# A change to a kernel

A Trainium2 kernel in raw Bass. Each change is traced through the code before it is run; then its result is given, and at the end why.

## The inputs

The reference program's inputs, by name, type and shape:

~~~text
x: float32 [32, 32, 512]
ctx_768: float32 [32, 257, 384]
mask_BxS_bk0: bool [32, 32]
L0_xattn_Wq: float32 [512, 512]
L0_xattn_Wkv: float32 [1024, 384]
L0_attn_Wq: float32 [512, 1024]
L0_attn_bq: float32 [1024]
L0_attn_Wk: float32 [512, 1024]
L0_attn_bk: float32 [1024]
L0_attn_Wv: float32 [512, 1024]
L0_attn_bv: float32 [1024]
L0_attn_Wb: float32 [512, 16]
L0_attn_bb: float32 [16]
L0_attn_Wfd: float32 [512, 16]
L0_attn_bfd: float32 [16]
L0_attn_fast_decay_bias: float32 [16]
L0_attn_Wsd: float32 [512, 16]
L0_attn_bsd: float32 [16]
L0_attn_slow_decay_bias: float32 [16]
L0_attn_Wfg: float32 [512, 16]
L0_attn_bfg: float32 [16]
L0_attn_Wsg: float32 [512, 16]
L0_attn_bsg: float32 [16]
L0_attn_Wg: float32 [512, 1024]
L0_attn_bg: float32 [1024]
L0_attn_onorm_w: float32 [64]
L0_attn_Wo: float32 [1024, 512]
L0_attn_bo: float32 [512]
L0_attn_resonance_flux: float32 []
L0_ffn_router_w: float32 [512, 8]
L0_ffn_gate_proj: float32 [8, 512, 1408]
L0_ffn_up_proj: float32 [8, 512, 1408]
L0_ffn_down_proj: float32 [8, 1408, 512]
~~~

## The kernel

This version passes the check below. Parts that the changes do not touch are left out, as marked.

~~~python
from contextlib import ExitStack, contextmanager
import concourse.bass as bass
from concourse import mybir
F32 = mybir.dt.float32
F32R = mybir.dt.float32r
U8 = mybir.dt.uint8
I32 = mybir.dt.int32
ALU = mybir.AluOpType
ACT = mybir.ActivationFunctionType
AX = mybir.AxisListType
P = 128
B, N, C = 32, 32, 512
TOK = B * N
NT = TOK // P
BT = P // N
KC = C // P
M, CY = 257, 384
KY = CY // P
HX, DX = 16, 32
HG = P // DX
H, DK = 16, 64
# ... lines 22 to 30 stand in the diff
RING = 4
NB = -(-F // BLK)
TILES = (2 * TOK + E * (P - 1)) // P
NG = 5
EPS = 1e-5
@contextmanager
def cleared_semaphores(nc):
    made = []
    def sem(name):
        made.append(nc.alloc_semaphore(name))
        return made[-1]
# ... lines 42 to 44 left out
class Chain:
    def __init__(self, eng, sem):
        self.eng, self.sem, self.n, self.base = eng, sem, 0, 0
    def link(self, ins):
        self.n += 1
        ins.then_inc(self.sem, 1)
        self.eng.wait_ge(self.sem, self.base + self.n)
def layer_norm(nc, tag, x_nat, xnT, ident, psum, row_scale=None, residual_T=None, before=None, after=None, xn=None):
    with ExitStack() as ctx:
        sb = lambda name, shape: ctx.enter_context(nc.sbuf_tensor(tag + name, shape, F32))
        sem = lambda name: ctx.enter_context(nc.semaphore(tag + name))
        stats, mv = sb("stats", [P, NT, 6]), sb("mv", [P, NT, 2])
        var, std, rs = sb("var", [P, NT]), sb("std", [P, NT]), sb("rs", [P, NT])
        xn = xn if xn is not None else sb("xn", [P, NT, C])
        own, added, res_ready, var_ready, std_ready = sem("own"), sem("added"), sem("res"), sem("varr"), sem("stdr")
        xn_ready, tr_done, copied = sem("xnr"), sem("tr"), sem("cp")
        b = before or {}
        with nc.Block() as block:
            @block.sync
            def _(sp):
# ... lines 65 to 67 left out
            def _(pool):
# ... lines 69 to 71 left out
            def _(dve):
                ch = Chain(dve, own)
                if "vector" in b:
                    b["vector"](dve, ch)
                for t in range(NT):
                    if residual_T is not None:
                        dve.wait_ge(res_ready, t + 1)
                        nc.vector.tensor_tensor(x_nat[:, t, :], x_nat[:, t, :], psum[2 + t % 2], ALU.add).then_inc(added, 1)
                        dve.wait_ge(added, t + 1)
                    ins = nc.vector.bn_stats(stats[:, t, :], x_nat[:, t, :])
                ch.link(ins)
                for t in range(NT):
                    ins = nc.vector.bn_aggr(mv[:, t, :], stats[:, t, :])
# ... lines 85 to 94 left out
            def _(act):
# ... lines 96 to 102 left out
            def _(pe):
# ... lines 104 to 123 left out
def cross_attention(nc, d, ps, ident, x_nat, xnT, mask_scale):
    with ExitStack() as ctx:
        sb = lambda name, shape: ctx.enter_context(nc.sbuf_tensor(name, shape, F32))
        sem = lambda name: ctx.enter_context(nc.semaphore(name))
# ... lines 128 to 171 left out
        with nc.Block() as block:
            @block.tensor
            def _(pe):
                for i in range(2 * KC):
                    c, hf = i % KC, i // KC
# ... lines 177 to 192 left out
        sb = lambda name, shape: ctx.enter_context(nc.sbuf_tensor(name, shape, F32))
        sem = ctx.enter_context(cleared_semaphores(nc))
# ... lines 195 to 208 left out
        t_done, t_copied, o_done, o_taken, qb_done = sem("t_done"), sem("t_copied"), sem("o_done"), sem("o_taken"), sem("qb_done")
# ... lines 210 to 348 left out
def project(nc, d, ps, ident, xnT, v_nat):
    with ExitStack() as ctx:
        sb = lambda name, shape: ctx.enter_context(nc.sbuf_tensor(name, shape, F32))
        sem = lambda name: ctx.enter_context(nc.semaphore(name))
# ... lines 353 to 364 left out
        zeroed, consts, bias_done = sem("g_zeroed"), sem("p_consts"), sem("g_bias_done")
        pj_done, pj_used, sq_done, qq_mm, qq_used = sem("pj_done"), sem("pj_used"), sem("sq_done"), sem("qq_mm"), sem("qq_used")
# ... lines 367 to 372 left out
        with nc.Block() as block:
            @block.sync
            def _(sp):
# ... lines 376 to 400 left out
            def _(pool):
# ... lines 402 to 410 left out
            def _(pe):
                for hf in range(2):
                    cols = slice(hf * HALF, (hf + 1) * HALF)
# ... lines 414 to 437 left out
                    for t in range(hf * TH, (hf + 1) * TH):
                        tc = tile_cols(t)
                        for j in range(PAIRS):
# ... lines 441 to 445 left out
                            if j < 4:
                                for i in range(2):
                                    for a in range(2):
                                        rows = slice(a * DK, (a + 1) * DK)
                                        mm = pe.matmul(bank[a][:, i * 2 * P:(i + 1) * 2 * P], kqT[rows, 2 * j + i, 0, tc],
                                                       kqT[rows, 2 * j + i, :, tc], start=True, stop=True)
                            elif j < 6:
                                for i in range(4):
                                    for a in range(2):
                                        rows, c = slice(a * DK, (a + 1) * DK), (j - 4) * 4 + i
# ... lines 456 to 461 left out
            def take_pair(eng, copy, a, t, j):
# ... lines 463 to 468 left out
                if j == 6:
                    copy(v_nat[:, t, a * 512:(a + 1) * 512], bank).then_inc(used, 1)
                    return
                for b in range(BT):
                    rows = slice(b * N, (b + 1) * N)
# ... lines 474 to 479 left out
                    ins = copy(dst, src)
                ins.then_inc(used, 1)
            @block.vector
            def _(dve):
                dve.wait_ge(w_in[3], 16 * (2 * NG + 2))
                nc.vector.tensor_tensor(g_bias[:, :], g_bias[:, :], g_bias2[:, :], ALU.add).then_inc(bias_done, 1)
                for hf in range(2):
                    for c in range(HC):
                        dve.wait_ge(pj_used, hf * JOBS + HC + c + 1)
                        if hf * HC + c >= 2:
                            dve.wait_ge(qq_mm, hf * HC + c - 1)
                        nc.vector.tensor_tensor(q_sq[c % 2][:, :], kqT[:, c, 1, :], kqT[:, c, 1, :], ALU.mult).then_inc(sq_done, 1)
                    dve.wait_ge(qq_mm, (hf + 1) * HC)
                    nc.vector.tensor_copy(qq[:, hf * HALF:(hf + 1) * HALF], ps[6][0:H, :]).then_inc(qq_used, 1)
                    for t in range(hf * TH, (hf + 1) * TH):
# ... lines 495 to 497 left out
            def _(act):
                for hf in range(2):
                    cols = slice(hf * HALF, (hf + 1) * HALF)
                    if hf:
                        act.wait_ge(pair_done, hf * TH * PAIRS)
                    n = hf * JOBS
                    for part in (0, 1, 3, 2):
                        for c in range(HC if part < 3 else 1):
                            act.wait_ge(pj_done, n + 1)
                            if part == 3:
                                act.wait_ge(bias_done, 1)
                                nc.scalar.activation(gates[:, cols], ps[PJ_BANK[n % 3]][0:NG * H, :], ACT.Sigmoid,
                                                     bias=g_bias[:, 0:1]).then_inc(pj_used, 1)
                            else:
                                dst = vT[:, c, :] if part == 2 else kqT[:, c, part, :]
                                nc.scalar.activation(dst, ps[PJ_BANK[n % 3]], ACT.Silu,
                                                     bias=bias[:, part, c:c + 1]).then_inc(pj_used, 1)
                            n += 1
# ... lines 516 to 555 stand in the diff
            return ap.to_broadcast([P] + shape)
        with nc.Block() as block:
            @block.sync
            def _(sp):
# ... lines 560 to 711 stand in the diff
        sem = lambda name: ctx.enter_context(nc.semaphore(name))
        wg, wo = sb("wg", [P, KC, H * DK]), sb("wo", [P, HC, C])
# ... lines 714 to 729 stand in the diff
                sp.dma_start(wg[:, :, :], d["Wg"].rearrange("(k p) n -> p k n", p=P)).then_inc(w_in, 16)
                sp.dma_start(bg[:, :], d["bg"]).then_inc(w_in, 16)
                sp.dma_start(wo[:, :, :], d["Wo"].rearrange("(c p) n -> p c n", p=P)).then_inc(w_in, 16)
# ... lines 733 to 752 stand in the diff
                for a in range(2):
                    nc.gpsimd.memset(same_head[a * DK:(a + 1) * DK, a * DK:(a + 1) * DK], 1.0).then_inc(consts, 1)
            @block.tensor
            def _(pe):
                pe.wait_ge(w_in, 96)
                for n in range(2 * HC):
                    c, hf = n % HC, n // HC
                    if n >= 4:
                        pe.wait_ge(g_used, n - 3)
                    for k in range(KC):
                        mm = pe.matmul(ps[n % 4], wg[:, k, c * P:(c + 1) * P], xnT[:, k, hf * HALF:(hf + 1) * HALF],
                                       start=(k == 0), stop=(k == KC - 1))
                    mm.then_inc(g_done, 1)
                pe.wait_ge(g_used, 2 * HC)
# ... lines 767 to 793 stand in the diff
                        pe.matmul(ps[i], same_head[:, :], o_sq[:, 4 * i:4 * i + 4, :].rearrange("p c n -> p (c n)"),
                                  start=True, stop=True).then_inc(ss_done, 1)
                    pe.wait_ge(normed, t + 1)
                    for c in range(HC):
                        mm = pe.matmul(ps[2], o_g[:, c, :], wo[:, c, :], start=(c == 0), stop=(c == HC - 1))
                    mm.then_inc(y_done, 1)
            @block.scalar
            def _(act):
                act.wait_ge(w_in, 96)
                for n in range(2 * HC):
                    c, hf = n % HC, n // HC
                    act.wait_ge(g_done, n + 1)
# ... lines 806 to 814 stand in the diff
                    for a in range(2):
                        for i in range(2):
                            rows = slice(a * DK, (a + 1) * DK)
                            nc.scalar.activation(o_sq[rows, 4 * i:4 * i + 4, :].rearrange("p c n -> p (c n)"),
                                                 ps[4 + 2 * a + i][rows, :], ACT.Square).then_inc(o_squared, 1)
                    for i in range(2):
# ... lines 821 to 823 left out
                        nc.scalar.activation(o_rms[:, 4 * i:4 * i + 4, :].rearrange("p c n -> p (c n)"), ps[i], ACT.Sqrt,
                                             scale=1.0 / DK, bias=eps[:, 0:1]).then_inc(rms_done, 1)
            @block.vector
            def _(dve):
                dve.wait_ge(w_in, 96)
                dve.wait_ge(g_used, 2 * HC)
                for t in range(NT):
                    nc.vector.tensor_tensor(x_nat[:, t, :], x_nat[:, t, :], bo[:, :], ALU.add).then_inc(x_bias, 1)
                    dve.wait_ge(o_done, t + 1)
                    if t:
                        dve.wait_ge(y_done, t)
                    for a in range(2):
                        for i in range(2):
                            rows = slice(a * DK, (a + 1) * DK)
                            dve.wait_ge(o_squared, 4 * t + 2 * a + i + 1)
                            nc.vector.tensor_tensor(o_g[rows, 4 * i:4 * i + 4, :],
                                                    ps[4 + 2 * a + i][rows, :].rearrange("p (c n) -> p c n", c=4),
                                                    gT[rows, 4 * i:4 * i + 4, t * P:(t + 1) * P], ALU.mult).then_inc(o_gated, 1)
# ... lines 842 to 844 left out
                    dve.wait_ge(o_gated, 4 * (t + 1))
                    nc.vector.scalar_tensor_tensor(o_g[:, :, :], o_rms[:, :, :], w_norm[:, 0:1], o_g[:, :, :],
                                                   ALU.mult, ALU.mult).then_inc(normed, 1)
# ... lines 848 to 862 stand in the diff
        sb = lambda name, shape: ctx.enter_context(nc.sbuf_tensor(name, shape, F32))
        sem = lambda name: ctx.enter_context(nc.semaphore(name))
        router = sb("router", [P, KC, E])
        order = sb("order", [P, E])
        before_m, ones_m = sb("before_m", [P, P]), sb("ones_m", [P, P])
        lower8, steps, tile_no = sb("lower8", [P, E, E]), sb("steps", [P, NT]), sb("tile_no", [P, TILES])
# ... lines 869 to 872 left out
        spread, earlier, count = sb("spread", [P, NT, E, NT]), sb("earlier", [P, NT, E]), sb("count", [P, E])
        over, tiles, cube, start = sb("over", [P, E, NT]), sb("tiles", [P, E]), sb("cube", [P, E, E]), sb("start", [P, E])
        pos, picked = sb("pos", [P, NT, E]), sb("picked", [P, NT, E])
        slot_f, seen, which = sb("slot_f", [P, 2, NT]), sb("seen", [P, TILES, E - 1]), sb("which", [P, TILES])
        changed = sb("changed", [P, TILES])
        w_in, consts, scored, own, shifted, exp_done = sem("rt_in"), sem("rt_consts"), sem("scored"), sem("rt_own"), sem("shifted"), sem("rt_exp")
        counted, ranked, slots_ready, scattered = sem("counted"), sem("ranked"), sem("slots_ready"), sem("scattered")
        wide = lambda ap: ap[:, :, None].to_broadcast([P, NT, E])
        N_CONSTS = 4 + E + NT + (E - 1) + TILES
        with nc.Block() as block:
            @block.sync
            def _(sp):
                sp.dma_start(router[:, :, :], d["router_w"].rearrange("(k p) e -> p k e", p=P)).then_inc(w_in, 16)
            @block.gpsimd
            def _(pool):
# ... lines 888 to 902 left out
                for r in range(2):
                    for t in range(NT):
                        nc.gpsimd.indirect_dma_start(
                            out=d["x_slots"], out_offset=bass.IndirectOffsetOnAxis(ap=slot[:, r * NT + t:r * NT + t + 1], axis=0),
                            in_=xn3[:, t, :], in_offset=None).then_inc(scattered, 16)
                pool.wait_ge(scattered, 16 * 2 * NT)
            @block.tensor
            def _(pe):
# ... lines 911 to 921 left out
            def _(act):
# ... lines 923 to 925 left out
            def _(dve):
                link = Chain(dve, own).link
                tt, red = nc.vector.tensor_tensor, nc.vector.tensor_reduce
# ... lines 929 to 974 left out
def experts(nc, d, ps, ident, x_nat, slot, slot_w, tile_expert, out):
    with ExitStack() as ctx:
        sb = lambda name, shape, dt=F32: ctx.enter_context(nc.sbuf_tensor(name, shape, dt))
        sem = lambda name: ctx.enter_context(nc.semaphore(name))
# ... lines 979 to 994 left out
        summed, stored = sem("summed"), sem("stored")
# ... lines 996 to 999 left out
        with nc.Block() as block:
            @block.sync
            def _(sp):
# ... lines 1003 to 1090 left out
            def _(act):
# ... lines 1092 to 1145 left out
            def _(pool):
# ... lines 1147 to 1163 left out
            def _(dve):
                def split_x(s):
                    dve.wait_ge(xh_done, s + 1)
                    nc.vector.tensor_tensor(xl[s % 2][:, :, :].rearrange("p k n -> p (k n)"), ps[X_BANK],
                                            xh[s % 2][:, :, :].rearrange("p k n -> p (k n)").bitcast(F32),
                                            ALU.subtract).then_inc(xl_done, 1)
                def split_gate_up(n):
# ... lines 1171 to 1174 left out
                    nc.vector.tensor_tensor(gl[n % RING][:, :, :, 0:bw].rearrange("p k a f -> p (k a) f"),
                                            w_gu[:, :, :, b * BLK:b * BLK + bw].rearrange("p k a f -> p (k a) f"),
                                            gh[n % RING][:, :, :, 0:bw].rearrange("p k a f -> p (k a) f").bitcast(F32),
                                            ALU.subtract).then_inc(gl_done, 1)
# ... lines 1179 to 1181 left out
                for n in range(STEPS + 1):
# ... lines 1183 to 1191 left out
                    if n:
# ... lines 1193 to 1197 left out
                        nc.vector.tensor_tensor(hl[m % 2][:, 0:bw // P, :].rearrange("p c n -> p (c n)"),
                                                ps[H_BANK + m % 2][:, 0:bw],
                                                hh[m % 2][:, 0:bw // P, :].rearrange("p c n -> p (c n)").bitcast(F32),
                                                ALU.subtract).then_inc(hl_done, 1)
                    if n % NB == 2 and n // NB + 1 < TILES:
                        split_x(n // NB + 1)
                for t in range(NT):
                    dve.wait_ge(y_in[t], 32)
                    for r in range(2):
                        nc.vector.scalar_tensor_tensor(x_nat[:, t, :], yg[r][t][:, :], slot_w[:, r, t:t + 1], x_nat[:, t, :],
                                                       ALU.mult, ALU.add).then_inc(summed, 1)
                        dve.wait_ge(summed, 2 * t + r + 1)
def perceiver_layer(nc, d, out):
    with ExitStack() as ctx:
        sb = lambda name, shape, dt=F32: ctx.enter_context(nc.sbuf_tensor(name, shape, dt))
        ps = [ctx.enter_context(nc.psum_tensor(f"bank{i}", [P, 512], F32))[:, :] for i in range(8)]
        ident = sb("ident", [P, P])
        x_nat = sb("x_nat", [P, NT, C])
        mask_scale = sb("mask_scale", [P, NT])
        weight = sb("weight", [P, NT, E])
# ... lines 1218 to 1227 stand in the diff
    import concourse.bacc as bacc
    from concourse.bass_utils import run_bass_kernel_spmd as run
    a = {k: np.asarray(v) for k, v in inputs.items()}
    lay = np.ascontiguousarray
    arrays = {
        "x": lay(a["x"].reshape(TOK, C)),
# ... lines 1234 to 1241 left out
    for name in ("bq", "bk", "bv", "bg"):
        arrays[name] = lay(a["L0_attn_" + name].reshape(HC, P).T)
    for name in ("bb", "bfd", "bsd", "bfg", "bsg", "fast_decay_bias", "slow_decay_bias", "onorm_w"):
        arrays[name] = lay(a["L0_attn_" + name].reshape(-1, 1))
    arrays["bo"] = lay(a["L0_attn_bo"].reshape(1, C))
# ... lines 1247 to 1250 left out
    d = {k: nc.dram_tensor("in_" + k, v.shape, mybir.dt.from_np(v.dtype), kind="ExternalInput").ap()
         for k, v in arrays.items()}
    for name, shape in SCRATCH.items():
# ... lines 1254 to 1258 left out
~~~

## The check

Each version is built for the chip and then run in the instruction-level simulator with its race detector on. The run must end, and the outputs must be finite and agree with the reference within bounds. A version can fail by a data race, a semaphore race, a deadlock, NaN or inf, wrong values, a read of memory that it has not written, or a refusal by the build. The simulator fills memory that was never written with NaN and refuses most reads of bytes that still belong to an earlier tile.

## Change 1, to the kernel above

~~~diff
--- before.py
+++ after.py
@@ -22,9 +22,13 @@
 HC = H * DK // P
 HALF = TOK // 2
 TH = HALF // P
-BH = B // 2
-SG = BH * H // P
+SG = B * H // P
 BS = P // H
+W = 8
+NZ = 10
+PSI = 8
+PROD = 2 * SG * sum(W * min(x + W, N - 1) for x in range(0, N, W))
+CAP_SCALE = 1.0 / DK ** 2
 E, F = 8, 1408
 FC = F // P
 BLK = 256
@@ -516,40 +520,34 @@
                     for t in range(hf * TH, (hf + 1) * TH):
                         for j in range(PAIRS):
                             take_pair(act, nc.scalar.copy, 1, t, j)
-def recurrence(nc, d, hf):
+def recurrence(nc, d):
     with ExitStack() as ctx:
-        sb = lambda name, shape: ctx.enter_context(nc.sbuf_tensor(f"{name}_{hf}", shape, F32))
-        sem = lambda name: ctx.enter_context(nc.semaphore(f"{name}_{hf}"))
+        sb = lambda name, shape: ctx.enter_context(nc.sbuf_tensor(name, shape, F32))
+        sem = lambda name: ctx.enter_context(nc.semaphore(name))
         G = sb("r_gram", [P, SG, N, 3, N])
         gt = sb("r_gates", [P, SG, NG + 1, N])
-        kk = sb("r_kk", [P, SG, N, N, 2])
-        coef = sb("r_coef", [P, SG, N, 2 * N])
-        outw = sb("r_outw", [P, SG, 2 * N, N])
-        prod = sb("r_prod", [P, 2 * SG, N, 2 * N])
+        bk = sb("r_bk", [P, SG, N, N])
+        outw = sb("r_outw", [P, SG, N, N])
+        prod, q_prod = sb("r_prod", [P, PROD]), sb("r_qprod", [P, SG * N * N // 4])
         rkq, inv = sb("r_rkq", [P, SG, 2, N]), sb("r_inv", [P, SG, 2, N])
-        neg_beta = sb("r_nbeta", [P, SG, N])
-        cf = sb("r_cf", [P, SG, N, 9])
-        kap, tmp = sb("r_kap", [P, SG, N]), sb("r_tmp", [P, SG, N])
+        bk2, rho, kap, tmp = sb("r_bk2", [P, SG, N]), sb("r_rho", [P, SG, N]), sb("r_kap", [P, SG, N]), sb("r_tmp", [P, SG, N])
+        cf = prod[:, 0:SG * N * NZ].rearrange("p (s t k) -> p s t k", s=SG, t=N)
+        mix, wz = sb("r_mix", [P, 3, NZ]), sb("r_wz", [P, SG, N, 3, NZ])
         rf = sb("r_rf", [P, 1])
-        blank = sb("r_blank", [P, C]) if hf == 0 else None
-        mix = sb("r_mix", [P, 3, 9])
-        wz = sb("r_wz", [P, SG, N, 3, 9])
-        z = sb("r_z", [P, SG, 9])
-        phi = sb("r_phi", [P, SG, 2, 2 * N])
-        psi = [sb(f"r_psi{i}", [P, SG, 2, 2 * N]) for i in range(2)]
-        y = sb("r_y", [P, SG, 2, 2 * N])
-        pred = sb("r_pred", [P, 2 * SG, N])
-        vp = sb("r_vp", [P, 2 * SG, N])
-        dots = sb("r_dots", [P, SG, 3, N])
-        zz, n2 = sb("r_zz", [P, SG, 3, 9]), sb("r_n2", [P, SG, 3])
-        nm, root, c2 = sb("r_nm", [P, SG, 2]), sb("r_root", [P, SG, 2]), sb("r_c2", [P, SG, 3])
-        cap = [sb(f"r_cap{i}", [P, SG, 2]) for i in range(2)]
-        cd = sb("r_cd", [P, SG, 2])
-        cg, outs, outsum = sb("r_cg", [P, SG, 2]), sb("r_outs", [P, SG, 2, 2 * N]), sb("r_outsum", [P, SG, 2 * N])
-        loaded, own, pool_own, sq_ready, sq_done, nm_ready, root_ready = (
-            sem("r_loaded"), sem("r_own"), sem("r_pool"), sem("r_sqr"), sem("r_sqd"), sem("r_nmr"), sem("r_rootr"))
-        psi_ready, out_done, stored, zeroed, coef_ready = sem("r_psir"), sem("r_outd"), sem("r_stored"), sem("r_zeroed"), sem("r_coefr")
-        blanked, blank_out = sem("r_blanked"), sem("r_blank_out")
+        half_low = sb("r_half_low", [P, W, W])
+        blank = outw[:, 0, 0:C // N, :].rearrange("p j t -> p (j t)")
+        z, zz, n2 = sb("r_z", [P, NZ, SG]), sb("r_zz", [P, SG, 3, NZ]), sb("r_n2", [P, 3, SG])
+        phi, pr, vp = sb("r_phi", [P, 2, SG, N]), sb("r_pr", [P, 2, SG, N]), sb("r_vp", [P, 2, SG, N])
+        dots = sb("r_dots", [P, 2, 2, SG, N])
+        psi = [sb(f"r_psi{i}", [P, 2, SG, N]) for i in range(PSI)]
+        cap = [sb(f"r_cap{i}", [P, 2, SG]) for i in range(PSI)]
+        nm, root = sb("r_nm", [P, 2, SG]), sb("r_root", [P, 2, SG])
+        cd, cdd = sb("r_cd", [P, 2, SG]), sb("r_cdd", [P, 3, SG])
+        cg, outs, outsum = sb("r_cg", [P, 2, SG]), sb("r_outs", [P, 2, SG, N]), sb("r_outsum", [P, SG, N])
+        loaded, own, zeroed, masked, sq_ready, sq_done = (sem("r_loaded"), sem("r_own"), sem("r_zeroed"), sem("r_masked"),
+                                                          sem("r_sqr"), sem("r_sqd"))
+        bk_ready, q_own, psi_ready, out_done, stored = sem("r_bkr"), sem("r_qown"), sem("r_psir"), sem("r_outd"), sem("r_stored")
+        nm_ready, root_ready, blank_out = sem("r_nmr"), sem("r_rootr"), sem("r_blank_out")
         LOADS = 2 * SG * BS + 1
         POOL_STEPS = 4
         def bc(ap, shape):
@@ -560,152 +558,168 @@
                 sp.dma_start(rf[:, :], d["rf"].to_broadcast([P, 1])).then_inc(loaded, 16)
                 for s in range(SG):
                     for i in range(BS):
-                        b = (hf * SG + s) * BS + i
+                        b = s * BS + i
                         rows = slice(i * H, (i + 1) * H)
                         sp.dma_start(G[rows, s, :, :, :].rearrange("h i e n -> h i (e n)"),
                                      d["gram"][b * N:(b + 1) * N, :].rearrange("i (h e) -> h i e", h=H)).then_inc(loaded, 16)
                         sp.dma_start(gt[rows, s, :, :],
                                      d["gates"].rearrange("(g h) t -> h g t", h=H)[:, :, b * N:(b + 1) * N]).then_inc(loaded, 16)
-                if hf == 0:
-                    sp.wait_ge(blanked, 1)
-                    sp.dma_start(d["x_slots"].rearrange("(s p) c -> p s c", p=P),
-                                 blank[:, None, :].to_broadcast([P, TILES, C])).then_inc(blank_out, 16)
-                    sp.wait_ge(blank_out, 16)
-                sp.wait_ge(coef_ready, 1)
+                sp.wait_ge(zeroed, 3)
+                sp.dma_start(d["x_slots"].rearrange("(s p) c -> p s c", p=P),
+                             blank[:, None, :].to_broadcast([P, TILES, C])).then_inc(blank_out, 16)
+                sp.wait_ge(blank_out, 16)
                 sp.wait_ge(out_done, N * POOL_STEPS)
                 for s in range(SG):
-                    seq = slice((hf * SG + s) * P, (hf * SG + s + 1) * P)
-                    sp.dma_start(d["coef"][seq, :], coef[:, s, :, :].rearrange("p j m -> p (j m)")).then_inc(stored, 16)
-                    sp.dma_start(d["outw"][seq, :], outw[:, s, :, :].rearrange("p m t -> p (m t)")).then_inc(stored, 16)
-                sp.wait_ge(stored, 32 * SG)
+                    sp.dma_start(d["outw"][s * P:(s + 1) * P, :], outw[:, s, :, :].rearrange("p j t -> p (j t)")).then_inc(stored, 16)
+                sp.wait_ge(stored, 16 * SG)
             @block.gpsimd
             def _(pool):
-                nc.gpsimd.memset(coef[:, :, :, :], 0.0).then_inc(zeroed, 1)
+                nc.gpsimd.memset(half_low[:, :, :], 0.0).then_inc(masked, 1)
+                nc.gpsimd.memset(z[:, 0:NZ - 1, :], 0.0).then_inc(zeroed, 1)
+                nc.gpsimd.memset(z[:, NZ - 1:NZ, :], 1.0).then_inc(zeroed, 1)
+                pool.wait_ge(masked, 1)
+                for x in range(W):
+                    if x:
+                        nc.gpsimd.memset(half_low[:, x, 0:x], 1.0).then_inc(masked, 1)
+                    nc.gpsimd.memset(half_low[:, x, x:x + 1], 0.5).then_inc(masked, 1)
                 nc.gpsimd.memset(outw[:, :, :, :], 0.0).then_inc(zeroed, 1)
-                nc.gpsimd.memset(z[:, :, 0:8], 0.0).then_inc(zeroed, 1)
-                nc.gpsimd.memset(z[:, :, 8:9], 1.0).then_inc(zeroed, 1)
-                nc.gpsimd.memset(phi[:, :, :, :], 0.0).then_inc(zeroed, 1)
-                if hf == 0:
-                    nc.gpsimd.memset(blank[:, :], 0.0).then_inc(blanked, 1)
-                pool.wait_ge(zeroed, 5)
-                nc.gpsimd.memset(phi[:, :, 0, 0:2 * N:2], 1.0).then_inc(zeroed, 1)
-                nc.gpsimd.memset(phi[:, :, 1, 1:2 * N:2], 1.0).then_inc(zeroed, 1)
+                q_link = Chain(pool, q_own).link
+                pool.wait_ge(loaded, 16 * LOADS)
+                pool.wait_ge(bk_ready, 1)
+                for i in range(N - 1, 0, -1):
+                    n = N - i
+                    part = q_prod[:, 0:SG * i * n].rearrange("p (s j t) -> p s j t", s=SG, j=i)
+                    q_link(nc.gpsimd.tensor_tensor(part, bc(bk[:, :, i, 0:i][:, :, :, None], [SG, i, n]),
+                                                   bc(G[:, :, i, 1, i:N][:, :, None, :], [SG, i, n]), ALU.mult))
+                    q_link(nc.gpsimd.tensor_tensor(G[:, :, 0:i, 1, i:N], G[:, :, 0:i, 1, i:N], part, ALU.subtract))
+                pool.wait_ge(zeroed, 3)
+                pool.wait_ge(blank_out, 16)
                 for t in range(N):
-                    m = 2 * (t + 1)
+                    u, m, n = t % PSI, t + 1, t * POOL_STEPS
                     pool.wait_ge(psi_ready, t + 1)
-                    n = t * POOL_STEPS
-                    nc.gpsimd.tensor_tensor(cg[:, :, :], cap[t % 2][:, :, :], gt[:, :, 3:5, t], ALU.mult).then_inc(out_done, 1)
+                    nc.gpsimd.tensor_tensor(cg[:, :, :], cap[u][:, :, :], gt[:, :, 3:5, t].rearrange("p s e -> p e s"),
+                                            ALU.mult).then_inc(out_done, 1)
                     pool.wait_ge(out_done, n + 1)
-                    nc.gpsimd.tensor_tensor(outs[:, :, :, 0:m], psi[t % 2][:, :, :, 0:m], bc(cg[:, :, :, None], [SG, 2, m]),
+                    nc.gpsimd.tensor_tensor(outs[:, :, :, 0:m], psi[u][:, :, :, 0:m], bc(cg[:, :, :, None], [2, SG, m]),
                                             ALU.mult).then_inc(out_done, 1)
                     pool.wait_ge(out_done, n + 2)
-                    nc.gpsimd.tensor_tensor(outsum[:, :, 0:m], outs[:, :, 0, 0:m], outs[:, :, 1, 0:m], ALU.add).then_inc(out_done, 1)
+                    nc.gpsimd.tensor_tensor(outsum[:, :, 0:m], outs[:, 0, :, 0:m], outs[:, 1, :, 0:m], ALU.add).then_inc(out_done, 1)
                     pool.wait_ge(out_done, n + 3)
-                    nc.gpsimd.tensor_tensor(outw[:, :, 0:m, t].rearrange("p s (i k) -> p s i k", k=2),
-                                            outsum[:, :, 0:m].rearrange("p s (i k) -> p s i k", k=2),
-                                            bc(G[:, :, 0:t + 1, 1, t][:, :, :, None], [SG, t + 1, 2]), ALU.mult).then_inc(out_done, 1)
+                    nc.gpsimd.tensor_tensor(outw[:, :, 0:m, t], outsum[:, :, 0:m], G[:, :, 0:m, 1, t], ALU.mult).then_inc(out_done, 1)
             @block.scalar
             def _(act):
                 act.wait_ge(sq_ready, 1)
                 nc.scalar.activation(inv[:, :, :, :], rkq[:, :, :, :], ACT.Sqrt).then_inc(sq_done, 1)
                 for t in range(N):
                     act.wait_ge(nm_ready, t + 1)
-                    nc.scalar.activation(root[:, :, :], nm[:, :, :], ACT.Sqrt, scale=1.0 / DK ** 2).then_inc(root_ready, 1)
+                    nc.scalar.activation(root[:, :, :], nm[:, :, :], ACT.Sqrt).then_inc(root_ready, 1)
             @block.vector
             def _(dve):
-                ch = Chain(dve, own)
-                link = ch.link
+                link = Chain(dve, own).link
                 tt, ts, red = nc.vector.tensor_tensor, nc.vector.tensor_scalar, nc.vector.tensor_reduce
+                stt = nc.vector.scalar_tensor_tensor
                 Gf = G[:, :, :, :, :].rearrange("p s i e n -> p s (i e n)")
                 diag = lambda e: Gf[:, :, e * N:e * N + (N - 1) * (3 * N + 1) + 1:3 * N + 1]
+                beta, rk, rq = gt[:, :, 0, :], rkq[:, :, 0, :], rkq[:, :, 1, :]
                 dve.wait_ge(loaded, 16 * LOADS)
-                dve.wait_ge(zeroed, 7)
                 ts(rkq[:, :, 0, :], diag(0), 1e-6, None, ALU.add)
                 ts(rkq[:, :, 1, :], gt[:, :, NG, :], 1e-6, None, ALU.add).then_inc(sq_ready, 1)
                 rf1 = rf[:, 0:1]
-                ts(mix[:, 0, 2:3], rf1, 0.0, 1.0, ALU.mult, ALU.add)
-                ts(mix[:, 2, 4:5], rf1, 0.0, 1.0, ALU.mult, ALU.add)
-                ts(mix[:, 0, 3:4], rf1, 2.0, None, ALU.mult)
-                ts(mix[:, 2, 3:4], rf1, 2.0, None, ALU.mult)
-                ts(mix[:, 1, 2:3], rf1, 1.0, None, ALU.mult)
-                ts(mix[:, 1, 4:5], rf1, 1.0, None, ALU.mult)
-                tt(mix[:, 0, 4:5], rf1, rf1, ALU.mult)
-                tt(mix[:, 2, 2:3], rf1, rf1, ALU.mult)
-                link(ts(mix[:, 1, 3:4], rf1, rf1, 1.0, ALU.mult, ALU.add))
-                nc.vector.tensor_copy(mix[:, :, 5:8], mix[:, :, 2:5])
-                red(mix[:, :, 8:9], mix[:, :, 2:5], AX.X, ALU.add)
-                nc.vector.scalar_tensor_tensor(mix[:, :, 0], mix[:, :, 2], 2.0, mix[:, :, 3], ALU.mult, ALU.add)
-                link(nc.vector.scalar_tensor_tensor(mix[:, :, 1], mix[:, :, 4], 2.0, mix[:, :, 3], ALU.mult, ALU.add))
+                ts(mix[:, 0, 6:7], rf1, 0.0, 1.0, ALU.mult, ALU.add)
+                ts(mix[:, 2, 8:9], rf1, 0.0, 1.0, ALU.mult, ALU.add)
+                ts(mix[:, 0, 7:8], rf1, 2.0, None, ALU.mult)
+                ts(mix[:, 2, 7:8], rf1, 2.0, None, ALU.mult)
+                ts(mix[:, 1, 6:7], rf1, 1.0, None, ALU.mult)
+                ts(mix[:, 1, 8:9], rf1, 1.0, None, ALU.mult)
+                tt(mix[:, 0, 8:9], rf1, rf1, ALU.mult)
+                tt(mix[:, 2, 6:7], rf1, rf1, ALU.mult)
+                link(ts(mix[:, 1, 7:8], rf1, rf1, 1.0, ALU.mult, ALU.add))
+                red(mix[:, :, 9:10], mix[:, :, 6:9], AX.X, ALU.add)
+                ts(mix[:, :, 2:6:3], mix[:, :, 6:9:2], 2.0, None, ALU.mult)
+                nc.vector.tensor_copy(mix[:, :, 3], mix[:, :, 7])
+                nc.vector.tensor_copy(mix[:, :, 4], mix[:, :, 7])
+                link(stt(mix[:, :, 0], mix[:, :, 6], 2.0, mix[:, :, 7], ALU.mult, ALU.add))
+                link(stt(mix[:, :, 1], mix[:, :, 8], 2.0, mix[:, :, 7], ALU.mult, ALU.add))
+                ts(mix[:, :, 0:6], mix[:, :, 0:6], CAP_SCALE, None, ALU.mult)
+                link(ts(mix[:, :, 9:10], mix[:, :, 9:10], CAP_SCALE, None, ALU.mult))
                 dve.wait_ge(sq_done, 1)
                 link(nc.vector.reciprocal(rkq[:, :, :, :], inv[:, :, :, :]))
+                link(tt(rho[:, :, :], beta, rk, ALU.mult))
+                link(tt(bk2[:, :, :], rho[:, :, :], rk, ALU.mult))
+                for x in range(0, N, W):
+                    ins = tt(bk[:, :, x:x + W, 0:x + W], G[:, :, x:x + W, 0, 0:x + W], bc(bk2[:, :, x:x + W, None], [SG, W, x + W]), ALU.mult)
+                ins.then_inc(bk_ready, 1)
+                link(tt(kap[:, :, :], bk2[:, :, :], beta, ALU.mult))
+                link(tt(kap[:, :, :], kap[:, :, :], diag(0), ALU.mult))
+                tt(cf[:, :, :, 9], kap[:, :, :], diag(2), ALU.mult)
+                link(tt(tmp[:, :, :], beta, kap[:, :, :], ALU.subtract))
+                for x in range(2):
+                    link(tt(cf[:, :, :, x], tmp[:, :, :], rk, ALU.mult))
+                link(stt(tmp[:, :, :], beta, -2.0, kap[:, :, :], ALU.mult, ALU.add))
+                link(tt(tmp[:, :, :], tmp[:, :, :], rk, ALU.mult))
+                link(tt(tmp[:, :, :], tmp[:, :, :], rk, ALU.mult))
+                nc.vector.tensor_copy(cf[:, :, :, 2:6], bc(tmp[:, :, :, None], [SG, N, 4]))
+                for x in range(6, 9):
+                    ts(cf[:, :, :, x], beta, 0.0, 1.0, ALU.mult, ALU.add)
+                for x in range(2):
+                    nc.vector.tensor_copy(phi[:, x, :, :], rho[:, :, :])
+                    link(tt(gt[:, :, 3 + x, :], gt[:, :, 3 + x, :], rq, ALU.mult))
+                dve.wait_ge(masked, 2 * W)
+                for x in range(0, N, W):
+                    vv = G[:, :, x:x + W, 2, x:x + W]
+                    tt(vv, vv, bc(half_low[:, None, :, :], [SG, W, W]), ALU.mult)
                 for s in range(SG):
-                    kkq = G[:, s, :, 0:2, :]
-                    link(tt(kkq, kkq, bc(rkq[:, s, None, :, :], [N, 2, N]), ALU.mult))
-                    link(tt(kkq.rearrange("p i e n -> p i (e n)"), kkq.rearrange("p i e n -> p i (e n)"),
-                            bc(rkq[:, s, 0, :, None], [N, 2 * N]), ALU.mult))
-                    tt_last = nc.vector.tensor_copy(kk[:, s, :, :, :], bc(G[:, s, :, 0, :][:, :, :, None], [N, N, 2]))
-                beta = gt[:, :, 0, :]
-                link(tt(kap[:, :, :], beta, beta, ALU.mult))
-                link(tt(kap[:, :, :], kap[:, :, :], diag(0), ALU.mult))
-                ts(neg_beta[:, :, :], beta, -1.0, None, ALU.mult)
-                tt(cf[:, :, :, 0], beta, kap[:, :, :], ALU.subtract)
-                tt(cf[:, :, :, 1], beta, kap[:, :, :], ALU.subtract)
-                for i in range(2, 5):
-                    for s in range(SG):
-                        nc.vector.scalar_tensor_tensor(cf[:, s, :, i], beta[:, s, :], -2.0, kap[:, s, :], ALU.mult, ALU.add)
-                fd, sd = gt[:, :, 1, :], gt[:, :, 2, :]
-                tt(cf[:, :, :, 5], fd, fd, ALU.mult)
-                tt(cf[:, :, :, 6], fd, sd, ALU.mult)
-                tt(cf[:, :, :, 7], sd, sd, ALU.mult)
-                link(tt(cf[:, :, :, 8], kap[:, :, :], diag(2), ALU.mult))
-                for s in range(SG):
-                    ins = tt(wz[:, s, :, :, :], bc(cf[:, s, :, None, :], [N, 3, 9]), bc(mix[:, None, :, :], [N, 3, 9]), ALU.mult)
+                    ins = tt(wz[:, s, :, :, :], bc(cf[:, s, :, None, :], [N, 3, NZ]), bc(mix[:, None, :, :], [N, 3, NZ]), ALU.mult)
                 link(ins)
+                dve.wait_ge(bk_ready, 1)
+                for i in range(N - 2, 0, -1):
+                    n = N - 1 - i
+                    part = prod[:, 0:SG * i * n].rearrange("p (s j t) -> p s j t", s=SG, j=i)
+                    link(tt(part, bc(bk[:, :, i, 0:i][:, :, :, None], [SG, i, n]),
+                            bc(G[:, :, i, 0, i + 1:N][:, :, None, :], [SG, i, n]), ALU.mult))
+                    link(tt(G[:, :, 0:i, 0, i + 1:N], G[:, :, 0:i, 0, i + 1:N], part, ALU.subtract))
+                dve.wait_ge(zeroed, 2)
                 for t in range(N):
-                    m = 2 * t
+                    u, m = t % PSI, t + 1
                     if t:
-                        link(tt(y[:, :, :, 0:m], phi[:, :, :, 0:m],
-                                bc(kk[:, :, t, 0:t, :].rearrange("p s i k -> p s (i k)")[:, :, None, :], [SG, 2, m]), ALU.mult))
-                        for st in range(2):
-                            ins = tt(prod[:, st::2, 0:t, 0:m], coef[:, :, 0:t, 0:m],
-                                     bc(y[:, :, st, None, 0:m], [SG, t, m]), ALU.mult)
+                        link(tt(pr[:, :, :, 0:t], phi[:, :, :, 0:t], bc(G[:, None, :, 0:t, 0, t], [2, SG, t]), ALU.mult))
+                        rows = [(x, min(x + W, m), min(x + W, t)) for x in range(0, m, W)]
+                        parts, at = [], 0
+                        for lo, hi, cols in rows:
+                            size = 2 * SG * (hi - lo) * cols
+                            parts.append(prod[:, at:at + size].rearrange("p (a s i j) -> p a s i j", a=2, s=SG, i=hi - lo))
+                            at += size
+                        for (lo, hi, cols), part in zip(rows, parts):
+                            for a in range(2):
+                                ins = tt(part[:, a], G[:, :, lo:hi, 2, 0:cols],
+                                         bc(pr[:, a, :, None, 0:cols], [SG, hi - lo, cols]), ALU.mult)
                         link(ins)
-                        link(red(pred[:, :, 0:t], prod[:, :, 0:t, 0:m], AX.X, ALU.add))
-                        for st in range(2):
-                            ins = tt(prod[:, st::2, 0:t + 1, 0:t], G[:, :, 0:t + 1, 2, 0:t],
-                                     bc(pred[:, st::2, None, 0:t], [SG, t + 1, t]), ALU.mult)
-                        link(tt(coef[:, :, 0:t, m:m + 2].rearrange("p s j k -> p s k j"),
-                                pred[:, :, 0:t].rearrange("p (s k) j -> p s k j", k=2),
-                                bc(neg_beta[:, :, t][:, :, None, None], [SG, 2, t]), ALU.mult))
-                        link(red(vp[:, :, 0:t + 1], prod[:, :, 0:t + 1, 0:t], AX.X, ALU.add))
-                    ins = nc.vector.tensor_copy(coef[:, :, t, m:m + 2], bc(beta[:, :, t][:, :, None], [SG, 2]))
-                    if t == N - 1:
-                        ins.then_inc(coef_ready, 1)
-                    if t:
-                        nc.vector.tensor_copy(z[:, :, 0:2], vp[:, :, t].rearrange("p (s k) -> p s k", k=2))
-                        vpv = vp[:, :, 0:t].rearrange("p (s k) j -> p s k j", k=2)
-                        tt(dots[:, :, 0:2, 0:t], vpv, bc(pred[:, 0::2, None, 0:t], [SG, 2, t]), ALU.mult)
-                        link(tt(dots[:, :, 2, 0:t], vp[:, 1::2, 0:t], pred[:, 1::2, 0:t], ALU.mult))
-                        link(red(z[:, :, 2:5], dots[:, :, :, 0:t], AX.X, ALU.add))
-                    link(tt(zz[:, :, :, :], wz[:, :, t, :, :], bc(z[:, :, None, :], [SG, 3, 9]), ALU.mult))
-                    link(red(n2[:, :, :], zz[:, :, :, :], AX.X, ALU.add))
-                    ts(nm[:, :, :], n2[:, :, 0:3:2], 0.0, None, ALU.max).then_inc(nm_ready, 1)
-                    if t >= 2:
-                        dve.wait_ge(out_done, (t - 1) * POOL_STEPS)
-                    u = t % 2
-                    w = m + 2
-                    nc.vector.scalar_tensor_tensor(psi[u][:, :, 0, 0:w], phi[:, :, 1, 0:w], rf1, phi[:, :, 0, 0:w], ALU.mult, ALU.add)
-                    nc.vector.scalar_tensor_tensor(psi[u][:, :, 1, 0:w], phi[:, :, 0, 0:w], rf1, phi[:, :, 1, 0:w], ALU.mult, ALU.add)
+                        for (lo, hi, cols), part in zip(rows, parts):
+                            ins = red(vp[:, :, :, lo:hi].rearrange("p a s i -> p (a s) i"),
+                                      part.rearrange("p a s i j -> p (a s) i j"), AX.X, ALU.add)
+                        link(ins)
+                        nc.vector.tensor_copy(z[:, 0:2, :], vp[:, :, :, t])
+                        for a in range(2):
+                            ins = tt(dots[:, a, :, :, 0:t], vp[:, :, :, 0:t], bc(pr[:, a, None, :, 0:t], [2, SG, t]), ALU.mult)
+                        link(ins)
+                        link(red(z[:, 2:6, :], dots[:, :, :, :, 0:t].rearrange("p a b s t -> p (a b) s t"), AX.X, ALU.add))
+                    link(tt(zz[:, :, :, :], wz[:, :, t, :, :], bc(z[:, :, :].rearrange("p k s -> p s k")[:, :, None, :], [SG, 3, NZ]), ALU.mult))
+                    link(red(n2[:, :, :].rearrange("p r s -> p s r"), zz[:, :, :, :], AX.X, ALU.add))
+                    if t >= PSI:
+                        dve.wait_ge(out_done, (t - PSI + 1) * POOL_STEPS)
+                    ts(nm[:, :, :], n2[:, 0:3:2, :], 0.0, None, ALU.max).then_inc(nm_ready, 1)
+                    stt(psi[u][:, 0, :, 0:m], phi[:, 1, :, 0:m], rf1, phi[:, 0, :, 0:m], ALU.mult, ALU.add)
+                    stt(psi[u][:, 1, :, 0:m], phi[:, 0, :, 0:m], rf1, phi[:, 1, :, 0:m], ALU.mult, ALU.add)
                     dve.wait_ge(root_ready, t + 1)
                     link(ts(root[:, :, :], root[:, :, :], 1.0, None, ALU.max))
                     nc.vector.reciprocal(cap[u][:, :, :], root[:, :, :]).then_inc(psi_ready, 1)
                     dve.wait_ge(psi_ready, t + 1)
                     if t < N - 1:
-                        tt(c2[:, :, 0:2], cap[u][:, :, :], bc(cap[u][:, :, 0:1], [SG, 2]), ALU.mult)
-                        tt(c2[:, :, 2:3], cap[u][:, :, 1:2], cap[u][:, :, 1:2], ALU.mult)
-                        link(tt(cd[:, :, :], cap[u][:, :, :], gt[:, :, 1:3, t + 1], ALU.mult))
-                        tt(z[:, :, 5:8], n2[:, :, :], c2[:, :, :], ALU.mult)
-                        link(tt(phi[:, :, :, 0:w], psi[u][:, :, :, 0:w], bc(cd[:, :, :, None], [SG, 2, w]), ALU.mult))
+                        link(tt(cd[:, :, :], cap[u][:, :, :], gt[:, :, 1:3, t + 1].rearrange("p s e -> p e s"), ALU.mult))
+                        tt(cdd[:, 0:2, :], cd[:, :, :], bc(cd[:, 0:1, :], [2, SG]), ALU.mult)
+                        link(tt(cdd[:, 2:3, :], cd[:, 1:2, :], cd[:, 1:2, :], ALU.mult))
+                        tt(z[:, 6:9, :], n2[:, :, :], cdd[:, :, :], ALU.mult)
+                        link(tt(phi[:, :, :, 0:m], psi[u][:, :, :, 0:m], bc(cd[:, :, :, None], [2, SG, m]), ALU.mult))
 def outputs(nc, d, ps, x_nat, xnT, v_nat):
     with ExitStack() as ctx:
         sb = lambda name, shape: ctx.enter_context(nc.sbuf_tensor(name, shape, F32))
@@ -714,16 +728,14 @@
         bg, w_norm, bo, eps = sb("bg", [P, HC]), sb("w_norm", [P, 1]), sb("bo", [P, C]), sb("o_eps", [P, 1])
         same_head = sb("same_head", [P, P])
         gT = sb("gT", [P, HC, TOK])
-        coef = [sb(f"o_coef{s}", [P, H, 2 * N]) for s in range(2)]
-        outw = [sb(f"o_outw{s}", [P, BT, HC, N]) for s in range(2)]
-        u = sb("o_u", [P, BT, 512])
+        outw = [sb(f"o_outw{s}", [P, H, P]) for s in range(2)]
         o_sq, o_g, o_rms = sb("o_sq", [P, HC, P]), sb("o_g", [P, HC, P]), sb("o_rms", [P, HC, P])
         w_in, t_in = sem("ow_in"), [sem(f"ot_in{s}") for s in range(2)]
         consts, g_done, g_used = sem("o_consts"), sem("g_done"), sem("g_used")
-        u_done, u_copied, o_done, o_squared, o_gated = sem("u_done"), sem("u_copied"), sem("oo_done"), sem("o_squared"), sem("o_gated")
+        o_done, o_squared, o_gated = sem("oo_done"), sem("o_squared"), sem("o_gated")
         ss_done, rms_done, inv_done, normed, y_done, y_used = (sem("ss_done"), sem("rms_done"), sem("oinv_done"), sem("normed"),
                                                                sem("y_done"), sem("y_used"))
-        x_bias = sem("x_bias")
+        x_bias, blocks_zero = sem("x_bias"), sem("blocks_zero")
         with nc.Block() as block:
             @block.sync
             def _(sp):
@@ -733,20 +745,19 @@
                 for a in range(2):
                     sp.dma_start(w_norm[a * DK:(a + 1) * DK, :], d["onorm_w"]).then_inc(w_in, 16)
                 sp.dma_start(bo[:, :], d["bo"].to_broadcast([P, C])).then_inc(w_in, 16)
+                sp.wait_ge(blocks_zero, 2)
                 for t in range(NT):
                     s = t % 2
                     if t >= 2:
                         sp.wait_ge(o_done, t - 1)
                     for i in range(BT):
                         b = t * BT + i
-                        sp.dma_start(coef[s][i * N:(i + 1) * N, :, :],
-                                     d["coef"][b * H:(b + 1) * H, :].rearrange("h (j m) -> j h m", j=N)).then_inc(t_in[s], 16)
-                        for a in range(2):
-                            sp.dma_start(outw[s][a * DK:(a + 1) * DK, i, :, :],
-                                         d["outw"][b * H:(b + 1) * H, :].rearrange("(c a) (m t) -> a m c t", a=2, t=N)[a]
-                                         ).then_inc(t_in[s], 16)
+                        sp.dma_start(outw[s][i * N:(i + 1) * N, :, i * N:(i + 1) * N],
+                                     d["outw"][b * H:(b + 1) * H, :].rearrange("h (j t) -> j h t", j=N)).then_inc(t_in[s], 16)
             @block.gpsimd
             def _(pool):
+                for s in range(2):
+                    nc.gpsimd.memset(outw[s][:, :, :], 0.0).then_inc(blocks_zero, 1)
                 nc.gpsimd.memset(same_head[:, :], 0.0).then_inc(consts, 1)
                 nc.gpsimd.memset(eps[:, :], EPS).then_inc(consts, 1)
                 pool.wait_ge(consts, 2)
@@ -767,27 +778,15 @@
                 pe.wait_ge(consts, 4)
                 for t in range(NT):
                     s = t % 2
-                    pe.wait_ge(t_in[s], 16 * 3 * BT * (t // 2 + 1))
+                    pe.wait_ge(t_in[s], 16 * BT * (t // 2 + 1))
                     if t:
                         pe.wait_ge(y_used, t)
-                    for h in range(H):
-                        for i in range(BT):
-                            rows = slice(i * N, (i + 1) * N)
-                            a, c = h % 2, h // 2
-                            mm = pe.matmul(ps[i][a * DK:(a + 1) * DK, c * DK:(c + 1) * DK], coef[s][rows, h, :],
-                                           v_nat[rows, t, h * DK:(h + 1) * DK], start=True, stop=True)
-                    mm.then_inc(u_done, 1)
-                    pe.wait_ge(u_copied, BT * (t + 1))
-                    if t:
                         pe.wait_ge(o_gated, 4 * t)
                         pe.wait_ge(o_squared, 4 * t)
-                    for i in range(BT):
-                        for c in range(HC):
-                            for a in range(2):
-                                rows = slice(a * DK, (a + 1) * DK)
-                                col = (c % 4) * P + i * N
-                                mm = pe.matmul(ps[4 + 2 * a + c // 4][rows, col:col + N], u[rows, i, c * DK:(c + 1) * DK],
-                                               outw[s][rows, i, c, :], start=True, stop=True)
+                    for h in range(H):
+                        a, c = h % 2, h // 2
+                        mm = pe.matmul(ps[4 + 2 * a + c // 4][a * DK:(a + 1) * DK, (c % 4) * P:(c % 4 + 1) * P],
+                                       v_nat[:, t, h * DK:(h + 1) * DK], outw[s][:, h, :], start=True, stop=True)
                     mm.then_inc(o_done, 1)
                     pe.wait_ge(o_squared, 4 * (t + 1))
                     for i in range(2):
@@ -806,9 +805,6 @@
                     nc.scalar.activation(gT[:, c, hf * HALF:(hf + 1) * HALF], ps[n % 4], ACT.Silu, bias=bg[:, c:c + 1]).then_inc(g_used, 1)
                 act.wait_ge(consts, 4)
                 for t in range(NT):
-                    act.wait_ge(u_done, t + 1)
-                    for i in range(BT):
-                        nc.scalar.copy(u[:, i, :], ps[i]).then_inc(u_copied, 1)
                     act.wait_ge(o_done, t + 1)
                     if t:
                         act.wait_ge(ss_done, 2 * t)
@@ -848,15 +844,13 @@
                     dve.wait_ge(y_done, t + 1)
                     dve.wait_ge(x_bias, t + 1)
                     nc.vector.tensor_tensor(x_nat[:, t, :], x_nat[:, t, :], ps[2], ALU.add).then_inc(y_used, 1)
-def delta_rule(nc, d, ps, ident, x_nat, xnT, xn3):
+def delta_rule(nc, d, ps, ident, x_nat, xnT):
     with nc.sbuf_tensor("v_nat", [P, NT, H * DK], F32) as v_nat:
         project(nc, d, ps, ident, xnT, v_nat)
-        for hf in range(2):
-            recurrence(nc, d, hf)
+        recurrence(nc, d)
         outputs(nc, d, ps, x_nat, xnT, v_nat)
-    layer_norm(nc, "n3_", x_nat, xnT, ident, ps, xn=xn3)
 SCRATCH = {"v_last": (B, C), "gram": (TOK, H * 3 * N), "gates": ((NG + 1) * H, TOK),
-           "coef": (B * H, N * 2 * N), "outw": (B * H, 2 * N * N),
+           "outw": (B * H, N * N),
            "x_slots": (TILES * P, C), "y_slots": (TILES * P, C)}
 def route(nc, d, ps, xnT, xn3, weight, slot, slot_w, tile_expert):
     with ExitStack() as ctx:
@@ -1218,10 +1212,12 @@
         slot = sb("slot", [P, 2 * NT], I32)
         slot_w = sb("slot_w", [P, 2, NT])
         tile_expert = sb("tile_expert", [P, 2, TILES], I32)
-        with nc.sbuf_tensor("xnT", [P, KC, TOK], F32) as xnT, nc.sbuf_tensor("xn3", [P, NT, C], F32) as xn3:
+        with nc.sbuf_tensor("xnT", [P, KC, TOK], F32) as xnT:
             cross_attention(nc, d, ps, ident, x_nat, xnT, mask_scale)
-            delta_rule(nc, d, ps, ident, x_nat, xnT, xn3)
-            route(nc, d, ps, xnT, xn3, weight, slot, slot_w, tile_expert)
+            delta_rule(nc, d, ps, ident, x_nat, xnT)
+            with nc.sbuf_tensor("xn3", [P, NT, C], F32) as xn3:
+                layer_norm(nc, "n3_", x_nat, xnT, ident, ps, xn=xn3)
+                route(nc, d, ps, xnT, xn3, weight, slot, slot_w, tile_expert)
         experts(nc, d, ps, ident, x_nat, slot, slot_w, tile_expert, out)
 def kernel(**inputs):
     import numpy as np
~~~

### Trace

1. Hunks in order.
   - Constants: SG = 4, W = 8, NZ = 10, PSI = 8, PROD, CAP_SCALE.
   - `recurrence`: one call for all sequences. `bk`, `q_prod`, `half_low` and eight `psi`/`cap` slots are new; `coef` and `kk` go. `blank` and `cf` become views, and there are new semaphores `r_masked`, `r_bkr`, `r_qown`.
   - sync, gpsimd, scalar and vector bodies are rewritten.
   - `outputs`: `outw` is [P, H, P] in two slots and block diagonal; the `u` stage goes; `blocks_zero` is new.
   - `delta_rule`, SCRATCH, and the scope of `xn3`.

2. Does SBUF still hold it? Bytes per partition in `recurrence`: G 49152, gt 3072, bk 16384, outw 16384, prod 5056*4 = 20224, q_prod 4096, rkq and inv 2048, the four [SG, N] buffers 2048, mix 120, wz 15360, rf 4, half_low 256. Then z, zz, n2 688; phi, pr, vp 3072; dots 2048; psi 8192; cap 256; nm, root, cd, cdd, cg 176; outs and outsum 1536. Sum 145116.
   Outside: ident 512, x_nat 16384, mask_scale 32, weight 256, slot 64, slot_w 64, tile_expert 184, xnT 16384, v_nat 32768, sum 66648. Total 211764. Rounding each tensor up to 32 bytes adds 76, giving 211840. The Trainium skill's SBUF page gives about 208 KiB usable, 212992. About 1 KiB remains. Keeping the 16384-byte `xn3` alive would overflow; the diff moves it after `delta_rule`. It fits, narrowly.

3. Zeroing and `blank`. Pool increments `zeroed` for `z[:, 0:NZ - 1, :]`, `z[:, NZ - 1:NZ, :]`, then `outw`. Sync waits for 3 before storing from `outw[:, 0, 0:16, :]`, 512 contiguous floats. Can Pool overwrite them during the store? `pool.wait_ge(blank_out, 16)` precedes the output loop. DVE waits for 2 of the 3: all come from one FIFO engine, and each core takes its shares in order, so the two z memsets finish first. `masked` reaches 1 + 8 + 7 = 16 = `2 * W`, and the overlapping memsets follow `pool.wait_ge(masked, 1)`.

4. Loads: `LOADS` = 2*4*8 + 1 = 65; sync issues 1 + 32*2 = 65. Both Pool and DVE wait for 1040, the full count.

5. `bk`. DVE writes `bk[:, :, x:x + W, 0:x + W]`; readers use `bk[:, :, i, 0:i]`, inside the written blocks. Only the last of four writes increments `bk_ready`; DVE is FIFO, so the earlier ones finish before it. Pool changes only plane 1 of G, while DVE reads and changes planes 0 and 2. Bytes are disjoint, though interleaved.

6. Elimination. For i = 30 on DVE, n = 1, and rows 0:30 of column 31 lose `bk[30, j] * G[30, 0, 31]`. Is descending order right? The product of (I - beta k k^T) expanded by its first factor needs row i already final, and only larger indices feed it. So yes. Pool's plane 1 starts at i = 31 with columns i:N, since the query sees the update at its own t. Largest part: 4*16*16 = 1024 floats, the size of `q_prod`; DVE's largest is 960 of 5056. Each product and subtraction is linked.

7. `cf` lies in the first 1280 floats of `prod`. Elimination overwrites it after `link(ins)` on `wz`, its last reader. All ten columns are written before: 0, 1, 2:6, 6:9, 9. `diag(2)` feeds column 9 before `half_low` halves that diagonal.

8. Values. Rows of plane 2 now hold the strict lower part plus half the diagonal. Hence `vp` is L pr, and pr0 V pr0 is twice pr0 L pr0: `mix[:, :, 2:6:3]` takes the factor 2 on z[2] and z[5]. The cross term is the sum of z[3] and z[4], each weighted by mix 7. z[0:2] uses row t with columns below t, so no half diagonal enters. `phi` starts at beta*rk, the coefficient of the raw key; `tmp` carries rk and rk squared for columns 0:2 and 2:6; `gt[3:5]` absorbs rq. CAP_SCALE multiplies weights 0:6 and 9 only; z[6:9] already holds scaled `n2` times `cdd`. Thus Sqrt without scale agrees with before.

9. `prod` trips. t = 1: rows (0, 2, 1). t = 8: (0, 8, 8), (8, 9, 8). t = 31: four blocks of 8 rows with 8, 16, 24, 31 columns, 64*79 = 5056 floats, exactly PROD. Every element that `red` reads is written for a = 0 and 1.

10. Operand shapes. `dots[:, a, :, :, 0:t]`, `part[:, a]`, `zz` and the Pool parts each have three free dimensions, as in the earlier tensor_tensor calls. `(a b)`, `(a s)` merges have matching strides. `stt` operands have two. No Pool operand is in PSUM, and every compute operand in `recurrence` starts at partition 0.

11. DVE read-after-write. The Trainium skill's VectorE page says the drain alone does not cover it. `n2` is linked before `ts(nm...)`; `cd` before `cdd`; `cdd[2:3]` is linked, covering its unlinked FIFO predecessor; `phi` is linked, covering z[6:9]; `vp` and `dots` are linked on their last writes. `cf[:, :, :, 2:6]` and 6:9 are followed by the linked `gt` writes. No gap.

12. `psi` ring. At t = 8 DVE waits `out_done >= 4` before slot 0 is rewritten; Pool's t = 0 took 1 to 4. At t = 31 it needs 96, the end of t = 23. Can a cycle form? Pool waits on `bk_ready`, `blank_out` and `psi_ready`, none needing a later DVE turn. The last `out_done` is 128, which sync awaits. `nm` and `root` alternate through `nm_ready` and `root_ready`.

13. `outputs`. The two `outw` memsets precede the loads through `sp.wait_ge(blocks_zero, 2)`. Each tile has 4 DMAs into diagonal blocks, so `16 * BT * (t // 2 + 1)` is 64 for t = 0 and 128 for t = 2. Slot reuse at t = 2 waits `o_done >= 1`. Off-diagonal zeros stay. The product is K = 128, M = 64, N = 128; output starts at partition 0 or 64, within one bank, each with start and stop, so no open group loses bits.

14. Removed waits. `u_done` and `u_copied` go with their copies. Did `u_copied` also protect banks 0 and 1 from the next tile's `same_head` products? `pe.wait_ge(o_squared, 4 * (t + 1))` precedes them, and ScalarE finishes the former tile's Sqrt before that tile's Square in FIFO order. Banks 4 to 7 keep the waits on `o_gated` and `o_squared`, moved under `if t:`; at t = 0 the gates used only banks 0 to 3.

15. Storage: `outw` row b*H + h holds (j, t), and readers use the same order. `layer_norm` with tag n3 still precedes `route` and writes `xn3`. Uses of `BH` in left-out lines cannot be read; none is printed.

16. Weighing. No fault is found. The riskiest new access is Pool's blank view inside `outw`, closed by `pool.wait_ge(blank_out, 16)`; the thinnest margin is SBUF at about 1 KiB. Next comes Pool and DVE working on interleaved planes of G, disjoint by the middle index. The forecast is a pass.

Verdict before the run: it passes the check (chance of passing: 82 in 100).

### Result

The version passed the check. It also gave the right result on a Trainium2 chip.

## Why change 1 passed

A near version failed with a data race:

~~~text
PsumBankConflict: PSUM bank conflict (core 0): PE WRITE(bank4) and the earlier PE WRITE(bank4) both use PSUM bank 4, partitions 0-31, and nothing orders them: the earlier instruction is PE instruction #2210 and engine PE is only synchronized with PE instructions through #2203. PSUM collision: two Tensor Engine matmuls from different row tiles (stationary operands at SBUF partitions 0 and 32, tiling mode 32x64) write the same PSUM bank quadrant (partitions 0-63 and 0-63) without ordering. The PE array runs different row tiles of one tiling mode concurrently; on trn2 this is NRT error 1004 (PSUM_COLLISION) at 4 or more fp32 columns per matmul and silently wrong sums at 1-2 columns.
[cut]
~~~

From that version to this one:

~~~diff
--- before.py
+++ after.py
@@ -729,5 +729,5 @@
         same_head = sb("same_head", [P, P])
         gT = sb("gT", [P, HC, TOK])
-        outw = [sb(f"o_outw{s}", [P, H, N]) for s in range(2)]
+        outw = [sb(f"o_outw{s}", [P, H, P]) for s in range(2)]
         o_sq, o_g, o_rms = sb("o_sq", [P, HC, P]), sb("o_g", [P, HC, P]), sb("o_rms", [P, HC, P])
         w_in, t_in = sem("ow_in"), [sem(f"ot_in{s}") for s in range(2)]
@@ -736,5 +736,5 @@
         ss_done, rms_done, inv_done, normed, y_done, y_used = (sem("ss_done"), sem("rms_done"), sem("oinv_done"), sem("normed"),
                                                                sem("y_done"), sem("y_used"))
-        x_bias = sem("x_bias")
+        x_bias, blocks_zero = sem("x_bias"), sem("blocks_zero")
         with nc.Block() as block:
             @block.sync
@@ -746,4 +746,5 @@
                     sp.dma_start(w_norm[a * DK:(a + 1) * DK, :], d["onorm_w"]).then_inc(w_in, 16)
                 sp.dma_start(bo[:, :], d["bo"].to_broadcast([P, C])).then_inc(w_in, 16)
+                sp.wait_ge(blocks_zero, 2)
                 for t in range(NT):
                     s = t % 2
@@ -752,8 +753,10 @@
                     for i in range(BT):
                         b = t * BT + i
-                        sp.dma_start(outw[s][i * N:(i + 1) * N, :, :],
+                        sp.dma_start(outw[s][i * N:(i + 1) * N, :, i * N:(i + 1) * N],
                                      d["outw"][b * H:(b + 1) * H, :].rearrange("h (j t) -> j h t", j=N)).then_inc(t_in[s], 16)
             @block.gpsimd
             def _(pool):
+                for s in range(2):
+                    nc.gpsimd.memset(outw[s][:, :, :], 0.0).then_inc(blocks_zero, 1)
                 nc.gpsimd.memset(same_head[:, :], 0.0).then_inc(consts, 1)
                 nc.gpsimd.memset(eps[:, :], EPS).then_inc(consts, 1)
@@ -781,11 +784,8 @@
                         pe.wait_ge(o_gated, 4 * t)
                         pe.wait_ge(o_squared, 4 * t)
-                    for i in range(BT):
-                        rows = slice(i * N, (i + 1) * N)
-                        for h in range(H):
-                            a, c = h % 2, h // 2
-                            col = (c % 4) * P + i * N
-                            mm = pe.matmul(ps[4 + 2 * a + c // 4][a * DK:(a + 1) * DK, col:col + N],
-                                           v_nat[rows, t, h * DK:(h + 1) * DK], outw[s][rows, h, :], start=True, stop=True)
+                    for h in range(H):
+                        a, c = h % 2, h // 2
+                        mm = pe.matmul(ps[4 + 2 * a + c // 4][a * DK:(a + 1) * DK, (c % 4) * P:(c % 4 + 1) * P],
+                                       v_nat[:, t, h * DK:(h + 1) * DK], outw[s][:, h, :], start=True, stop=True)
                     mm.then_inc(o_done, 1)
                     pe.wait_ge(o_squared, 4 * (t + 1))
~~~

The version is most easily broken at the `mm = pe.matmul(...)` in `outputs` that writes banks 4 to 7. Bank `4 + 2 * a + c // 4` depends only on the head. A product on `v_nat[rows, t, ...]` with `rows = slice(i * N, (i + 1) * N)` would therefore send all four row tiles into the same quadrants.

The near version did that. Its message names stationary operands at partitions 0 and 32, tiling mode 32x64, bank 4. That fits `i = 0` and `i = 1` with `a = 0` and `c < 4`. The earlier instruction is #2210; the later is not numbered, so the exact pair is only likely. The rule is in the message and in the Trainium skill's PSUM page: different row tiles of one tiling mode must not write one bank and quadrant at once. Disjoint columns do not help.

The passing line takes `v_nat[:, t, ...]` and `outw[s][:, h, :]`, all 128 partitions, so no separate row tiles exist. Each sequence stays apart because `outw` is block diagonal: two memsets, `sp.wait_ge(blocks_zero, 2)`, then the DMA into `i * N:(i + 1) * N` of both axes.

In the earlier kernel `coef[s][rows, h, :]` wrote `ps[i]`, one bank per row tile, and `u[rows, ...]` wrote bank `4 + 2 * a + c // 4`, separate per row half.

The trace in hindsight. The forecast was right, but the deciding rule was never stated. Step 13 recorded "K = 128, M = 64, N = 128" and the `blocks_zero` wait, then closed on "no open group loses bits", not on row tiles; step 16 called the `blank` view riskiest. The recounted SBUF total of 211840 bytes, PROD of 5056 and the `out_done` values 4, 96 and 128 hold.

Step 10 is false in "`stt` operands have two": `mix[:, :, 0]` has one free dimension. Step 8's "Rows of plane 2 now hold the strict lower part plus half the diagonal" is true only of the columns that are read: `half_low` multiplies just the 8 by 8 diagonal blocks, and the elements to their right stay unmasked. Step 15 rested on left-out lines for `BH`. The pass settles for the simulator the space, the interleaved planes of G and the `blank` reuse; the chip result was also right.

To carry over. When a change splits a contraction over partition slices, or merges such slices, check whether matmuls from different row tiles write the same PSUM bank and quadrant; a full 128-partition product avoids this, but its values are right only if the unwanted blocks of one operand are zero, here by memsets ordered before the loads.
